# A change to a kernel

A Trainium2 kernel in Tile. Each change is traced through the code before it is run; then its result is given, and at the end why.

## The inputs

From the reference program:

~~~python
kernel_name = 'mk_seq_postln_d1_jaxref_r4_a0e41a'
_drawn_inputs = setup_inputs
def setup_inputs(seed: int=0):
    np.random.seed(seed)
    _w = jnp.asarray
    def _L0_attn_setup():
        import jax, jax.numpy as jnp
        import numpy as np
        D_MODEL, D_STATE, D_CONV, EXPAND = (256, 16, 4, 2)
        D_INNER = EXPAND * D_MODEL
        BATCH, SEQ = (2, 1024)
        key = jax.random.key(seed)
        ks = jax.random.split(key, 6)
        s = 0.02
        return {'input_tensor': jax.random.normal(ks[0], (BATCH, SEQ, D_MODEL), jnp.float32), 'W_in': jax.random.normal(ks[1], (D_MODEL, 2 * D_INNER), jnp.float32) * s, 'conv_w': jax.random.normal(ks[2], (D_INNER, 1, D_CONV), jnp.float32) * s, 'conv_b': jnp.zeros((D_INNER,), jnp.float32), 'W_x': jax.random.normal(ks[3], (D_INNER, 2 * D_STATE + 1), jnp.float32) * s, 'A_log': jnp.log(jnp.arange(1, D_STATE + 1, dtype=jnp.float32)), 'D_param': jnp.ones((D_INNER,), jnp.float32), 'W_out': jax.random.normal(ks[4], (D_INNER, D_MODEL), jnp.float32) * s}
    _L0_attn_in = _L0_attn_setup()
    def _L0_ffn_setup():
        import jax, jax.numpy as jnp
        import numpy as np
        D_MODEL, D_FF, N_EXP = (256, 1024, 8)
        key = jax.random.key(seed)
        ks = jax.random.split(key, 8)
        s = lambda fan_in: 1.0 / np.sqrt(fan_in)
        x = jax.random.normal(ks[0], (4, 512, D_MODEL), dtype=jnp.float32)
        Wr = jax.random.uniform(ks[1], (N_EXP, D_MODEL), jnp.float32, -s(D_MODEL), s(D_MODEL))
        br = jax.random.uniform(ks[2], (N_EXP,), jnp.float32, -s(D_MODEL), s(D_MODEL))
        W1 = jax.random.uniform(ks[3], (N_EXP, D_FF, D_MODEL), jnp.float32, -s(D_MODEL), s(D_MODEL))
        b1 = jax.random.uniform(ks[4], (N_EXP, D_FF), jnp.float32, -s(D_MODEL), s(D_MODEL))
        W2 = jax.random.uniform(ks[5], (N_EXP, D_MODEL, D_FF), jnp.float32, -s(D_FF), s(D_FF))
        b2 = jax.random.uniform(ks[6], (N_EXP, D_MODEL), jnp.float32, -s(D_FF), s(D_FF))
        return {'x': x, 'Wr': Wr, 'br': br, 'W1': W1, 'b1': b1, 'W2': W2, 'b2': b2}
    _L0_ffn_in = _L0_ffn_setup()
    _d = {'L0_attn_input_tensor': _L0_attn_in['input_tensor'], 'L0_attn_W_in': _L0_attn_in['W_in'], 'L0_attn_conv_w': _L0_attn_in['conv_w'], 'L0_attn_conv_b': _L0_attn_in['conv_b'], 'L0_attn_W_x': _L0_attn_in['W_x'], 'L0_attn_A_log': _L0_attn_in['A_log'], 'L0_attn_D_param': _L0_attn_in['D_param'], 'L0_attn_W_out': _L0_attn_in['W_out'], 'L0_ffn_Wr': _L0_ffn_in['Wr'], 'L0_ffn_br': _L0_ffn_in['br'], 'L0_ffn_W1': _L0_ffn_in['W1'], 'L0_ffn_b1': _L0_ffn_in['b1'], 'L0_ffn_W2': _L0_ffn_in['W2'], 'L0_ffn_b2': _L0_ffn_in['b2']}
    _x0 = _d['L0_attn_input_tensor']
    _d['L0_attn_input_tensor'] = jax.random.normal(jax.random.fold_in(jax.random.key(seed), 1), (1, 4096, 256), dtype=_x0.dtype)
    del _x0
    return _d
def setup_inputs(seed=0):
    import zlib
    import numpy as np
    out = dict(_drawn_inputs(seed))
    spreads = {'L0_attn_conv_b': (0.0, 0.354), 'L0_attn_D_param': (1.0, 0.6)}
    factors = {'L0_attn_W_in': 3.15,
     'L0_attn_conv_w': 8.0,
     'L0_attn_W_x': 8.0,
     'L0_attn_A_log': 8.0,
     'L0_attn_W_out': 2.937,
     'L0_ffn_b1': 4.035,
     'L0_ffn_b2': 3.17}
    for name, (base, spread) in spreads.items():
        noise = np.random.default_rng([zlib.crc32(name.encode()), seed]).standard_normal(out[name].shape)
        drawn = base * np.exp(spread * noise) if base else spread * noise
        out[name] = jnp.asarray(drawn.astype(out[name].dtype))
    for name, factor in factors.items():
        out[name] = (out[name] * factor).astype(out[name].dtype)
    return out
~~~

## The kernel

This version passes the check below.

~~~python
from contextlib import ExitStack
import concourse.bass as bass
import concourse.tile as tile
from concourse import mybir
from concourse._compat import with_exitstack
from concourse.masks import make_identity
F32 = mybir.dt.float32
I32 = mybir.dt.int32
BF16 = mybir.dt.bfloat16
F16 = mybir.dt.float16
AF = mybir.ActivationFunctionType
ALU = mybir.AluOpType
AX = mybir.AxisListType
PSUM = bass.MemoryType.PSUM
DRAM = bass.MemoryType.DRAM
P = 128
T, D = 4096, 256
DI, NS, KC = 512, 16, 4
NE, FF = 8, 1024
TB = 512
NB = T // TB
JT = TB // P
NT = T // P
DC = D // P
CC = DI // P
FC = FF // P
NSB = (T + NE * (P - 1)) // P
EARLY = {n: -(-(n * TB - NE * (P - 1)) // P) for n in (3, 5, 6)}
SURE = 37
WARM = 9
AHEAD = 2
SLOTS = 3
RUN = -(-(SURE - EARLY[6]) // SLOTS)
EPS = 1e-5
Q, H = 32, 64
OFF = 2 * NE * T
XW = 2 * NS + 1
O2 = DC * FF
OB = O2 + FC * D
OC = OB + FC
WROW = OC + D
RD, RB, RC = 0, 32, 64
NR = RC + NS
LOG_SERIES = (0.33333338, 0.19999444, 0.14308298, 0.1071537, 0.1214478)
@with_exitstack
def mamba_moe(
    ctx: ExitStack,
    tc: tile.TileContext,
    x: bass.AP,
    xT: bass.AP,
    W_in: bass.AP,
    W_x: bass.AP,
    W_out: bass.AP,
    W_outT: bass.AP,
    small: bass.AP,
    experts: bass.AP,
    out: bass.AP,
):
    nc = tc.nc
    ctx.enter_context(tc.manual_schedule(engines={mybir.EngineType.PE}))
    const = ctx.enter_context(tc.tile_pool(name="const", bufs=1))
    dram = ctx.enter_context(tc.tile_pool(name="dram", bufs=1, space=DRAM))
    ps = ctx.enter_context(tc.tile_pool(name="ps", bufs=3, space=PSUM))
    a2 = ctx.enter_context(tc.tile_pool(name="a2", bufs=2))
    a3 = ctx.enter_context(tc.tile_pool(name="a3", bufs=3))
    def bank(tag, name, bufs=None):
        return ps.tile([P, 512], F32, tag=tag, name=name, bufs=bufs)
    x1d = dram.tile([T + 1, D], F32, name="x1d")
    st = {}
    def load(i):
        xTb = a2.tile([P, 2, DC, TB // 2], F32, tag="xTb", name=f"xTb{i}")
        if i:
            nc.sync.dma_start(xTb, xT[i])
        xb = a2.tile([P, JT, D + NE], F32, tag="xb", name=f"xb{i}")
        st[i] = {"xTb": xTb, "xb": xb}
    def load_rows(i):
        nc.sync.dma_start(
            st[i]["xb"][:, :, 0:D], x[i * TB : (i + 1) * TB, :].rearrange("(j p) d -> p j d", p=P)
        )
    load(0)
    win = const.tile([P, 2 * CC, DC, P], F32, name="win")
    nc.sync.dma_start(st[0]["xTb"][:, 0], xT[0, :, 0])
    nc.scalar.dma_start(win[:, 0], W_in[:, 0])
    nc.scalar.dma_start(st[0]["xTb"][:, 1], xT[0, :, 1])
    nc.sync.dma_start(win[:, 1:CC], W_in[:, 1:CC])
    small_ones = const.tile([P, small.shape[1]], F32, name="small")
    nc.scalar.dma_start(small_ones, small)
    nc.sync.dma_start(win[:, CC:], W_in[:, CC:])
    parts, at = [], 0
    for n in (CC * KC, CC, CC, DC * NE, NE, 1):
        parts.append(small_ones[:, at : at + n])
        at += n
    cw, cb, dp, wrs, brb, al = parts
    cw = cw.rearrange("p (c k) -> p c k", k=KC)
    al = al[0:NS]
    wr = const.tile([P, DC, Q], F32, name="wr")
    nc.vector.memset(wr, 0.0)
    nc.vector.tensor_copy(wr[:, :, 0:NE], wrs.rearrange("p (c e) -> p c e", e=NE))
    wx = const.tile([P, CC, H], F32, name="wx")
    nc.vector.memset(wx, 0.0)
    wout = const.tile([P, CC, D + NE], F32, name="wout")
    nega = const.tile([NS, 1], F32, name="nega")
    def load_later():
        nc.sync.dma_start(wx[:, :, 0:XW], W_x.rearrange("(c p) n -> p c n", p=P))
        nc.sync.dma_start(woutT, W_outT.rearrange("(c p) n -> p c n", p=P))
        nc.sync.dma_start(wout[:, :, 0:D], W_out.rearrange("(c p) d -> p c d", p=P))
        nc.sync.dma_start(x1d[T : T + 1, :], lists[0:1, 0:D])
    ident = const.tile([P, P], F32, name="ident")
    make_identity(nc, ident)
    eps = const.tile([P, 1], F32, name="eps")
    nc.gpsimd.memset(eps, EPS)
    ones = const.tile([P, P], F32, name="ones")
    nc.gpsimd.memset(ones, 1.0)
    idle = bank("tr", "idle", 2)
    for n in range(WARM):
        nc.tensor.transpose(idle[:, n % 4 * P : (n % 4 + 1) * P], ident, ident)
    def iota(shape, pattern, base, channel, name, dtype=F32):
        t = const.tile(shape, dtype, name=name)
        nc.gpsimd.iota(
            t, pattern=pattern, base=base, channel_multiplier=channel,
            allow_small_or_imprecise_dtypes=True,
        )
        return t
    back = iota([P, NE], [[-1, NE]], NE, 0, "back")
    part = iota([P, 1], [[0, 1]], 0, 1, "part")
    LH = NE * T // P // P
    lrow = iota([P, LH * P], [[P, LH * P]], 0, 0, "lrow", BF16)
    lcol = iota([P, P], [[1, P]], 0, 0, "lcol", BF16)
    prow = iota([P, LH], [[P * P, LH]], 0, P, "prow")
    blockno = iota([P, NSB], [[P, NSB]], 0, 0, "blockno")
    blockoff = iota([P, NSB], [[P, NSB]], OFF, 0, "blockoff")
    code = const.tile([P, NT], F32, name="code")
    for base, at in ((1, 0), (-T // 2, NT // 2)):
        nc.gpsimd.iota(
            code[:, at : at + NT // 2], pattern=[[P, NT // 2]], base=base, channel_multiplier=1,
            allow_small_or_imprecise_dtypes=True,
        )
    lists = const.tile([P, LH * P], F32, name="lists")
    nc.gpsimd.memset(lists, 0.0)
    oneb = const.tile([P, P], BF16, name="oneb")
    nc.vector.tensor_copy(oneb, ones)
    trib = const.tile([P, P], BF16, name="trib")
    nc.gpsimd.affine_select(
        trib, oneb, pattern=[[1, P]], compare_op=ALU.is_gt, fill=0.0, base=0,
        channel_multiplier=-1,
    )
    sr = const.tile([P, JT, NR], F32, name="sr")
    nc.gpsimd.memset(sr, 0.0)
    ones8 = const.tile([P, NE], F32, name="ones8")
    nc.gpsimd.memset(ones8, 1.0)
    earlier = const.tile([P, NB + 1, NE], BF16, name="earlier")
    nc.gpsimd.iota(
        earlier[:, 0, :], pattern=[[T // P, NE]], base=0, channel_multiplier=0,
        allow_small_or_imprecise_dtypes=True,
    )
    def layernorm(pool, rows, n, done, name):
        mv = pool.tile([P, n, 2], F32, tag="mv", name=f"mv{name}")
        for j in range(n):
            st = pool.tile([P, 6], F32, tag="st", name=f"st{name}_{j}")
            nc.vector.bn_stats(st, rows[:, j, :])
            nc.vector.bn_aggr(mv[:, j, :], st)
        sd = pool.tile([P, n], F32, tag="sd", name=f"sd{name}")
        nc.scalar.activation(sd, mv[:, :, 1], AF.Sqrt, bias=eps)
        nc.vector.reciprocal(sd, sd)
        for j in range(n):
            nc.vector.tensor_scalar(
                done[:, j, :], rows[:, j, :], mv[:, j, 0:1], sd[:, j : j + 1],
                ALU.subtract, ALU.mult,
            )
    index, weights = {}, {}
    taken = iota([P, NE], [[T, NE]], 0, 0, "taken")
    held = []
    r1 = ctx.enter_context(tc.tile_pool(name="r1", bufs=1))
    def order(b0, b):
        if b0 == EARLY[6] and b < SURE - b0:
            b = b % SLOTS * RUN + b // SLOTS
        return slice(b, b + 1)
    def table(b0, nb, columns, rows, early):
        def small(tag, shape, dtype=F32):
            return r1.tile([P, *shape], dtype, tag=tag, name=f"{tag}{b0}")
        def wide(a):
            return a.unsqueeze(1).to_broadcast([P, nb, NE])
        pn = bank("tr", f"pn{b0}", 2)
        nc.tensor.matmul(
            pn[:, 0:NE], lhsT=oneb, rhs=earlier[:, columns, :], start=True, stop=True
        )
        up = small("up", [NE], I32)
        nc.vector.tensor_scalar(
            up, pn[:, 0:NE], 0.0 if early else float(P - 1), None, ALU.add
        )
        nc.vector.tensor_scalar(up, up, -P, None, ALU.bitwise_and)
        whole = small("whole", [NE])
        nc.vector.tensor_tensor(whole, up, taken, ALU.subtract)
        ends = small("ends", [NE])
        nc.vector.tensor_tensor_scan(ends, ones8, whole, 0.0, ALU.mult, ALU.add)
        starts = small("starts", [NE])
        nc.vector.tensor_tensor(starts, ends, whole, ALU.subtract)
        if not early:
            total = const.tile([1, 1], I32, name="total")
            nc.vector.tensor_copy(total, ends[0:1, NE - 1 : NE])
            held.append(total)
        shift = small("shift", [NE])
        nc.vector.scalar_tensor_tensor(shift, taken, -float(OFF), starts, ALU.add, ALU.subtract)
        number = blockno[:, 0:nb].unsqueeze(2).to_broadcast([P, nb, NE])
        past = small("past", [nb, NE])
        nc.vector.tensor_tensor(past, wide(ends), number, ALU.is_le)
        here = small("here", [nb, NE])
        nc.vector.tensor_tensor(here, wide(starts), number, ALU.is_le)
        nc.vector.tensor_tensor(here, here, past, ALU.subtract)
        nc.vector.tensor_tensor(here, here, wide(shift), ALU.mult)
        row = small("row", [nb])
        nc.vector.tensor_reduce(row, here, AX.X, ALU.add)
        nc.vector.tensor_tensor(row, row, blockoff[:, 0:nb], ALU.add)
        pick = small("pick", [LH, nb])
        for h in range(LH):
            nc.vector.tensor_scalar(pick[:, h, :], row, prow[:, h : h + 1], None, ALU.is_equal)
        eb = small("eb", [nb])
        nc.vector.tensor_reduce(eb, past, AX.X, ALU.add)
        nc.vector.tensor_scalar(eb, eb, float(P), None, ALU.mult)
        if not early:
            same = small("same", [nb])
            nc.vector.tensor_tensor(same[:, 1:nb], eb[:, 1:nb], eb[:, 0 : nb - 1], ALU.is_equal)
            nc.vector.memset(same[:, 0:nb:RUN], 0.0)
            nc.vector.scalar_tensor_tensor(eb, same, float(NE * P), eb, ALU.mult, ALU.add)
        widx = const.tile([P, nb], I32, name=f"widx{b0}")
        nc.vector.tensor_scalar(widx, eb, part, None, ALU.add)
        for b in range(nb):
            weights[b0 + b] = widx[:, order(b0, b)]
        if early:
            left = small("left", [NE])
            nc.vector.tensor_scalar(left, starts, -1.0, float(nb * P), ALU.mult, ALU.add)
            nc.vector.scalar_tensor_tensor(left, left, 0.0, whole, ALU.max, ALU.min)
            nc.vector.tensor_tensor(taken, taken, left, ALU.add)
        def lookup():
            pi = bank("tr", f"pi{b0}", 2)
            for h in range(LH):
                nc.tensor.matmul(
                    pi[:, 0:nb], lhsT=lists[:, h * P : (h + 1) * P], rhs=pick[:, h, :],
                    start=(h == 0), stop=(h == LH - 1),
                )
            codes = small("codes", [nb])
            nc.scalar.copy(codes, pi[:, 0:nb])
            half = small("half", [nb])
            nc.vector.tensor_scalar(half, codes, 0.0, -float(T + 1), ALU.is_gt, ALU.mult)
            tidx = const.tile([P, nb], I32, name=f"tidx{b0}")
            nc.vector.scalar_tensor_tensor(tidx, codes, float(T), half, ALU.add, ALU.add)
            for b in range(nb):
                index[b0 + b] = rows, tidx[:, order(b0, b)]
        return lookup
    m2 = ctx.enter_context(tc.tile_pool(name="m2", bufs=2))
    m3 = ctx.enter_context(tc.tile_pool(name="m3", bufs=3))
    held_weights = [const.tile([P, WROW], F32, name=f"we{n}") for n in range(SLOTS)]
    woutT = held_weights[-1][:, 0 : DC * DI].rearrange("p (c n) -> p c n", c=DC)
    def router_weights():
        pw = bank("tr", "pw", 2)
        for dc in range(DC):
            nc.tensor.matmul(
                pw[:, 0:NE], lhsT=ones, rhs=wr[:, dc, 0:NE], start=(dc == 0), stop=(dc == DC - 1)
            )
        mean = const.tile([P, NE], F32, name="mean")
        nc.vector.tensor_scalar(mean, pw[:, 0:NE], 1.0 / D, None, ALU.mult)
        nc.vector.tensor_tensor(
            wr[:, :, 0:NE], wr[:, :, 0:NE], mean.unsqueeze(1).to_broadcast([P, DC, NE]),
            ALU.subtract,
        )
    def router_behind(half):
        po = bank("tr", f"pwo{half}", 2)
        pov = po[:, 0 : CC * NE].rearrange("p (c e) -> p c e", e=NE)
        cs = slice(half * CC // 2, (half + 1) * CC // 2)
        for c in range(CC)[cs]:
            for dc in range(DC):
                nc.tensor.matmul(
                    pov[:, c, :], lhsT=woutT[:, dc, c * P : (c + 1) * P], rhs=wr[:, dc, 0:NE],
                    start=(dc == 0), stop=(dc == DC - 1),
                )
        nc.scalar.copy(wout[:, cs, D : D + NE], pov[:, cs, :])
    xgs, wes, turned, hid, last, open_, ys = {}, {}, {}, {}, {}, {}, {}
    current = 0
    def prefetch(b):
        for n in range(b, min(b + AHEAD, NSB - 1) + 1):
            if n in index and n not in xgs:
                xgs[n] = m3.tile([P, D], F32, tag="xg", name=f"xg{n}", bufs=4)
                nc.gpsimd.indirect_dma_start(
                    out=xgs[n], out_offset=None, in_=x1d[0 : index[n][0], :],
                    in_offset=bass.IndirectOffsetOnAxis(ap=index[n][1], axis=0),
                )
            if n in weights and n not in wes:
                wes[n] = held_weights[n % SLOTS]
                nc.gpsimd.indirect_dma_start(
                    out=wes[n][:, :], out_offset=None, in_=experts,
                    in_offset=bass.IndirectOffsetOnAxis(ap=weights[n], axis=0),
                    bounds_check=NE * P - 1, oob_is_err=False,
                )
    def turn(b):
        px = bank("tr", f"pg{b}", 2)
        for dc in range(DC):
            nc.tensor.transpose(
                px[:, dc * P : (dc + 1) * P], xgs[b][:, dc * P : (dc + 1) * P], ident
            )
        turned[b] = m2.tile([P, DC * P], F32, tag="xgT", name=f"xgT{b}")
        nc.vector.tensor_copy(turned[b], px[:, 0 : DC * P])
    def hidden(b, half):
        we, xgT = wes[b], turned[b]
        if half == 0:
            hid[b] = m2.tile([P, FC, P], F32, tag="hT", name=f"hT{b}")
        hT = hid[b]
        ph = bank("mm", f"ph{b}_{half}")
        fcs = range(half * FC // 2, (half + 1) * FC // 2)
        for n, fc in enumerate(fcs):
            for dc in range(DC):
                at = dc * FF + fc * P
                nc.tensor.matmul(
                    ph[:, n * P : (n + 1) * P], lhsT=we[:, at : at + P],
                    rhs=xgT[:, dc * P : (dc + 1) * P],
                    start=(dc == 0), stop=(dc == DC - 1),
                )
        for n, fc in enumerate(fcs):
            bias = we[:, OB + fc : OB + fc + 1]
            if half == 0:
                nc.scalar.activation(hT[:, fc, :], ph[:, n * P : (n + 1) * P], AF.Relu, bias=bias)
            else:
                last[b] = nc.vector.tensor_scalar(
                    hT[:, fc, :], ph[:, n * P : (n + 1) * P], bias, 0.0, ALU.add, ALU.max
                )
    def close(b, half):
        we, hT = wes[b], hid[b]
        if half == 0:
            open_[b] = bank("o", f"pe{b}")
        py = open_[b]
        for fc in range(half * FC // 2, (half + 1) * FC // 2):
            at = O2 + fc * D
            nc.tensor.matmul(
                py[:, 0:D], lhsT=hT[:, fc, :], rhs=we[:, at : at + D],
                start=(fc == 0), stop=(fc == FC - 1),
            )
        if half == 0 or b == SURE - 1:
            return
        finish(b)
    def finish(b):
        xg, we, py = xgs[b], wes[b], open_[b]
        xs = m2.tile([P, D], F32, tag="xs", name=f"xs{b}")
        with tc.issue_after(last[b].ins):
            nc.vector.tensor_tensor(xs, xg, we[:, OC : OC + D], ALU.add)
        r = m2.tile([P, 1, D], F32, tag="r", name=f"r{b}")
        nc.vector.tensor_tensor(r[:, 0, :], py[:, 0:D], xs, ALU.add)
        if b < SURE:
            ys[b] = m2.tile([P, 1, D], F32, tag="y", name=f"y{b}")
        layernorm(m2, r, 1, ys[b], f"m{b}")
    def scatter(b):
        moved = nc.gpsimd.indirect_dma_start(
            out=out, out_offset=bass.IndirectOffsetOnAxis(ap=index[b][1], axis=0),
            in_=ys[b][:, 0, :], in_offset=None, bounds_check=T - 1, oob_is_err=False,
        )
        tc.declare_no_dep(moved.ins, group="rows", reason="blocks have no row in common")
        tc.add_to_no_dep_group("rows", moved.ins)
    def blocks(*span):
        nonlocal current
        for b in range(*span):
            current = b
            prefetch(b)
            if 0 < b < SURE:
                scatter(b - 1)
            if b not in turned:
                turn(b)
            hidden(b, 0)
            yield
            hidden(b, 1)
            yield
            if b + 1 in xgs and b + 1 < SURE:
                turn(b + 1)
            close(b, 0)
            yield
            close(b, 1)
            yield
    quarters = blocks(0, SURE)
    def expert(n=1):
        for _ in range(n):
            next(quarters)
    def project(i, c):
        s = st[i]
        xTb = s["xTb"]
        if c == 0:
            if i == 0:
                s["xc"] = a2.tile([P, CC, KC - 1 + TB], F32, tag="xc", name="xc0")
                nc.gpsimd.memset(s["xc"][:, :, 0 : KC - 1], 0.0)
            s["cv"] = a3.tile([P, CC, TB], F32, tag="cv", name=f"cv{i}")
            s["sg"] = a3.tile([P, CC, TB], F32, tag="sg", name=f"sg{i}")
        xc, cv, sg = s["xc"], s["cv"], s["sg"]
        pm = bank("mm", f"pm{i}_{c}")
        for at in (slice(0, 1), slice(1, 2)) if i == c == 0 else (slice(0, 2),):
            for dc in range(DC):
                nc.tensor.matmul(
                    pm.rearrange("p (h t) -> p h t", h=2)[:, at], lhsT=win[:, c, dc, :],
                    rhs=xTb[:, at, dc, :], start=(dc == 0), stop=(dc == DC - 1),
                )
        if c >= CC:
            evicted = nc.scalar.activation(sg[:, c - CC, :], pm, AF.Silu)
        else:
            nc.scalar.copy(xc[:, c, KC - 1 :], pm)
            acc = a3.tile([P, TB], F32, tag="acc", name=f"acc{i}_{c}")
            evicted = nc.scalar.activation(
                acc, pm, AF.Identity, scale=cw[:, c, KC - 1 : KC], bias=cb[:, c : c + 1]
            )
            for k in range(KC - 1):
                nc.vector.scalar_tensor_tensor(
                    acc, xc[:, c, k : k + TB], cw[:, c, k : k + 1], acc, ALU.mult, ALU.add
                )
            s["acc", c] = acc
        if ("acc", c - 2) in s:
            with tc.issue_after(evicted.ins):
                nc.scalar.activation(cv[:, c - 2, :], s["acc", c - 2], AF.Silu)
        if c == CC and i + 1 < NB:
            after = st[i + 1]["xc"] = a2.tile(
                [P, CC, KC - 1 + TB], F32, tag="xc", name=f"xc{i + 1}"
            )
            nc.gpsimd.tensor_copy(after[:, :, 0 : KC - 1], xc[:, :, TB : TB + KC - 1])
    def gauge(i):
        s_, cv = st[i], st[i]["cv"]
        px = bank("tr", f"px{i}", 2)
        for c in range(CC):
            g = c % 2 * H
            nc.tensor.matmul(
                px[g : g + H, :], lhsT=wx[:, c, :], rhs=cv[:, c, :],
                start=(c < 2), stop=(c >= CC - 2), tile_position=(0, g),
            )
        s_["pxs"] = a2.tile([P, TB], F32, tag="pxs", name=f"pxs{i}", bufs=1)
        nc.scalar.copy(s_["pxs"], px)
    def gauge_out(i):
        s_ = st[i]
        px = bank("tr", f"pxo{i}", 2)
        for j in range(JT):
            at = slice(j * P, (j + 1) * P)
            nc.tensor.transpose(px[:, at], s_["pxs"][:, at], ident)
        pxv = px.rearrange("p (j h n) -> p j h n", h=P // H, n=H)
        def by_state(a):
            return a.unsqueeze(2).to_broadcast([P, JT, NS])
        xd = a2.tile([P, JT, XW], F32, tag="xd", name=f"xd{i}", bufs=1)
        parts = a2.tile([P, JT, 2, XW], F32, tag="parts", name=f"parts{i}", bufs=1)
        nc.scalar.copy(parts, pxv[:, :, :, 0:XW])
        nc.vector.tensor_tensor(xd, parts[:, :, 0, :], parts[:, :, 1, :], ALU.add)
        nc.scalar.copy(sr[:, :, RC : RC + NS], xd[:, :, 1 + NS : XW])
        x0 = xd[:, :, 0]
        e = a2.tile([P, JT], F32, tag="e", name=f"e{i}")
        nc.vector.scalar_tensor_tensor(e, x0, -1.0, x0, ALU.mult, ALU.min)
        grown = nc.scalar.activation(e, e, AF.Exp)
        if i == 0:
            with tc.issue_after(grown.ins):
                nc.scalar.activation(nega, al, AF.Exp)
            nc.vector.tensor_scalar(nega, nega, -1.0, None, ALU.mult)
        s = a2.tile([P, JT], F32, tag="s", name=f"s{i}")
        nc.vector.tensor_scalar(s, e, 2.0, None, ALU.add)
        nc.vector.reciprocal(s, s)
        nc.vector.tensor_tensor(s, s, e, ALU.mult)
        w = a2.tile([P, JT], F32, tag="w", name=f"w{i}")
        nc.vector.tensor_tensor(w, s, s, ALU.mult)
        q = a2.tile([P, JT], F32, tag="q", name=f"q{i}")
        nc.vector.tensor_scalar(q, w, LOG_SERIES[-1], None, ALU.mult)
        for a in LOG_SERIES[-2::-1]:
            nc.vector.scalar_tensor_tensor(q, q, a, w, ALU.add, ALU.mult)
        nc.vector.scalar_tensor_tensor(q, q, 1.0, s, ALU.add, ALU.mult)
        delta = a2.tile([P, JT], F32, tag="delta", name=f"delta{i}")
        nc.vector.tensor_scalar(delta, x0, 0.0, None, ALU.max)
        nc.vector.scalar_tensor_tensor(
            sr[:, :, RD : RD + NS], by_state(q), 2.0, by_state(delta), ALU.mult, ALU.add
        )
        nc.vector.tensor_tensor(
            sr[:, :, RB : RB + NS], xd[:, :, 1 : 1 + NS], sr[:, :, RD : RD + NS], ALU.mult
        )
    def scan(i):
        s_, cv = st[i], st[i]["cv"]
        hbefore = st[i - 1]["h"] if i else None
        pt = bank("tr", f"pt{i}", 2)
        for j in range(JT):
            nc.tensor.transpose(pt[0:NR, j * P : (j + 1) * P], sr[:, j, :], ident)
        dA = a2.tile([NS, TB], F32, tag="dA", name=f"dA{i}", bufs=1)
        nc.scalar.activation(dA, pt[RD : RD + NS, :], AF.Exp, scale=nega)
        dBx = a2.tile([NS, TB], F32, tag="dBx", name=f"dBx{i}", bufs=1)
        nc.vector.tensor_tensor(dBx, pt[RB : RB + NS, :], cv[0:NS, 0, :], ALU.mult)
        h = a2.tile([NS, TB], F32, tag="h", name=f"h{i}")
        nc.vector.tensor_tensor_scan(
            h, dA, dBx, 0.0 if hbefore is None else hbefore[:, TB - 1 : TB],
            ALU.mult, ALU.add,
        )
        hC = a2.tile([NS, TB], F32, tag="hC", name=f"hC{i}", bufs=1)
        nc.vector.tensor_tensor(hC, pt[RC : RC + NS, :], h, ALU.mult)
        s_["h"], s_["hC"] = h, hC
    def gate(i):
        cv, sg = st[i]["cv"], st[i]["sg"]
        py = bank("o", f"py{i}")
        nc.tensor.matmul(py, lhsT=ones[0:NS, :], rhs=st[i]["hC"], start=True, stop=True)
        for c in range(CC):
            nc.vector.scalar_tensor_tensor(
                cv[:, c, :], cv[:, c, :], dp[:, c : c + 1], py, ALU.mult, ALU.add
            )
            eng = nc.vector if c == CC - 1 or (c % 2 and i >= NB - 2) else nc.gpsimd
            eng.tensor_tensor(sg[:, c, :], cv[:, c, :], sg[:, c, :], ALU.mult)
    def look(i):
        prx = bank("tr", f"prx{i}", 2)
        n = TB // 2
        for dc in range(DC):
            for h in range(2):
                g = (2 * dc + h) * Q
                nc.tensor.matmul(
                    prx[g : g + Q, 0:n], lhsT=wr[:, dc, :],
                    rhs=st[i]["xTb"][:, h, dc, :], start=True, stop=True,
                    tile_position=(0, g),
                )
        st[i]["rx"] = a2.tile([P, n], F32, tag="rx", name=f"rx{i}")
        nc.scalar.copy(st[i]["rx"], prx[:, 0:n])
    def look_out(i):
        pf = bank("tr", f"pf{i}", 2)
        for s in range(2):
            at = slice(s * P, (s + 1) * P)
            nc.tensor.transpose(pf[:, at], st[i]["rx"][:, at], ident)
        pfv = pf[:, 0 : 2 * P].rearrange("p (s c h e) -> p s c h e", s=2, c=DC, h=2)
        beside = st[i]["xb"][:, :, D : D + NE].rearrange("p (h s) e -> p h s e", s=2)
        parts = a2.tile([P, 2, DC, 2, NE], F32, tag="rparts", name=f"rparts{i}", bufs=1)
        for s in range(2):
            nc.scalar.copy(parts[:, s], pfv[:, s, :, :, 0:NE])
        turned_parts = parts.rearrange("p s c h e -> p c h s e")
        nc.vector.tensor_tensor(beside, turned_parts[:, 0], turned_parts[:, 1], ALU.add)
    def project_out(i, j):
        s_, sg, xb = st[i], st[i]["sg"], st[i]["xb"]
        po = bank("o", f"po{i}_{j}")
        for c in range(CC):
            nc.tensor.matmul(
                po[:, 0 : D + NE], lhsT=sg[:, c, j * P : (j + 1) * P], rhs=wout[:, c, :],
                start=(c == 0), stop=(c == CC - 1),
            )
        nc.vector.tensor_tensor(xb[:, j, :], po[:, 0 : D + NE], xb[:, j, :], ALU.add)
        if j == 0:
            s_["mv"] = a2.tile([P, JT, 2], F32, tag="mva", name=f"mva{i}")
        sta = a2.tile([P, 6], F32, tag="sta", name=f"sta{i}_{j}")
        nc.vector.bn_stats(sta, xb[:, j, 0:D])
        nc.vector.bn_aggr(s_["mv"][:, j, :], sta)
        if j < JT - 1:
            return
        mv = s_["mv"]
        sd = s_["sd"] = a2.tile([P, JT], F32, tag="sda", name=f"sda{i}")
        nc.scalar.activation(sd, mv[:, :, 1], AF.Sqrt, bias=eps)
        nc.vector.reciprocal(sd, sd)
        nm = a2.tile([P, JT], F32, tag="nma", name=f"nma{i}")
        nc.vector.scalar_tensor_tensor(nm, mv[:, :, 0], -1.0, sd, ALU.mult, ALU.mult)
        x1 = a2.tile([P, JT, D], F32, tag="x1", name=f"x1{i}", bufs=1)
        for j in range(JT):
            nc.scalar.activation(
                x1[:, j, :], xb[:, j, 0:D], AF.Identity,
                scale=sd[:, j : j + 1], bias=nm[:, j : j + 1],
            )
        nc.sync.dma_start(
            x1d[i * TB : (i + 1) * TB, :].rearrange("(j p) d -> p j d", p=P), x1
        )
    def choose(i):
        sd = st[i]["sd"]
        def by_expert(a):
            return a.unsqueeze(2).to_broadcast([P, JT, NE])
        def by_token(a):
            return a.unsqueeze(1).to_broadcast([P, JT, NE])
        lg = a2.tile([P, JT, NE], F32, tag="lg", name=f"lg{i}")
        nc.vector.tensor_tensor(lg, st[i]["xb"][:, :, D : D + NE], by_expert(sd), ALU.mult)
        nc.vector.tensor_tensor(lg, lg, by_token(brb), ALU.add)
        best = a2.tile([P, JT], F32, tag="best", name=f"best{i}")
        nc.vector.tensor_reduce(best, lg, AX.X, ALU.max)
        nc.vector.tensor_tensor(lg, lg, by_expert(best), ALU.is_equal)
        nc.vector.tensor_tensor(lg, lg, by_token(back), ALU.mult)
        nc.vector.tensor_reduce(best, lg, AX.X, ALU.max)
        oh = a2.tile([P, JT, NE], BF16, tag="oh", name=f"oh{i}")
        nc.vector.tensor_tensor(oh, by_token(back), by_expert(best), ALU.is_equal)
        here = a2.tile([P, NE], F32, tag="here", name=f"here{i}")
        nc.vector.tensor_reduce(here, oh.rearrange("p j e -> p e j"), AX.X, ALU.add)
        nc.vector.tensor_tensor(earlier[:, i + 1, :], earlier[:, i, :], here, ALU.add)
        st[i]["oh"], st[i]["best"] = oh, best
    def rank(i):
        oh, best = st[i]["oh"], st[i]["best"]
        pr = bank("tr", f"pr{i}", 2)
        prv = pr[:, 0 : JT * NE]
        nc.tensor.matmul(
            prv, lhsT=trib, rhs=oh.rearrange("p j e -> p (j e)"), start=True, stop=False
        )
        ohr = oh.rearrange("p j e -> p (j e)")
        for n in range(JT - 1, 0, -1):
            nc.tensor.matmul(
                prv[:, n * NE :], lhsT=oneb, rhs=ohr[:, 0 : (JT - n) * NE], start=False, stop=False
            )
        nc.tensor.matmul(
            prv.rearrange("p (j e) -> p j e", e=NE), lhsT=oneb,
            rhs=earlier[:, i, :].unsqueeze(1).to_broadcast([P, JT, NE]), start=False, stop=True,
        )
        rk = a2.tile([P, JT, NE], F32, tag="rk", name=f"rk{i}")
        nc.scalar.copy(rk, prv.rearrange("p (j e) -> p j e", e=NE))
        nc.vector.tensor_tensor(rk, rk, oh, ALU.mult)
        nc.vector.tensor_reduce(best, rk, AX.X, ALU.add)
        at = a2.tile([P, JT], I32, tag="at", name=f"at{i}")
        nc.vector.tensor_copy(at, best)
        col = a2.tile([P, JT], I32, tag="col", name=f"col{i}")
        nc.vector.tensor_scalar(col, at, P - 1, None, ALU.bitwise_and)
        row = a2.tile([P, JT], F32, tag="row", name=f"row{i}")
        nc.vector.tensor_tensor(row, best, col, ALU.subtract)
        rowh = a2.tile([P, JT, LH * P], F16, tag="rowh", name=f"rowh{i}", bufs=1)
        colh = a2.tile([P, JT, P], F16, tag="colh", name=f"colh{i}", bufs=1)
        nc.vector.tensor_tensor(
            colh, lcol.unsqueeze(1).to_broadcast([P, JT, P]),
            col.unsqueeze(2).to_broadcast([P, JT, P]), ALU.is_equal,
        )
        for j in range(JT):
            (nc.vector if i >= NB - 3 else nc.gpsimd).tensor_scalar(
                rowh[:, j, :], lrow, row[:, j : j + 1],
                code[:, i * JT + j : i * JT + j + 1], ALU.is_equal, ALU.mult,
            )
        st[i]["rowh"], st[i]["colh"] = rowh, colh
    def place(i):
        rowh, colh = st[i]["rowh"], st[i]["colh"]
        pz = bank("tr", f"pz{i}", 2)
        for h in range(LH):
            for j in range(JT):
                nc.tensor.matmul(
                    pz[:, h * P : (h + 1) * P], lhsT=rowh[:, j, h * P : (h + 1) * P],
                    rhs=colh[:, j, :], start=(j == 0), stop=(j == JT - 1),
                )
        nc.vector.tensor_tensor(lists, lists, pz[:, 0 : LH * P], ALU.add)
    lookups = {}
    def blocks_of(i):
        done = len(weights)
        if i + 1 in EARLY:
            lookups[i] = table(done, EARLY[i + 1] - done, i + 1, (i + 1) * TB, True)
        elif i == NB - 1:
            lookups[i] = table(done, NSB - done, NB, T + 1, False)
        prefetch(current)
    def tokens_of(i):
        if i in lookups:
            lookups[i]()
            prefetch(current)
    def have(i):
        return 0 <= i < NB
    for k in range(NB):
        if have(k + 1):
            load(k + 1)
        if k == 0:
            load_later()
            load_rows(0)
        if have(k + 1):
            load_rows(k + 1)
        a, b, c = k - 1, k - 2, k - 3
        fill = {NB - 2: (0, 0, 0, 0, 0, 0, 0, 4), NB - 1: (1, 1, 2, 1, 1, 1, 1, 1)}.get(k, (0,) * 8)
        project(k, 0)
        if k == 2:
            router_behind(1)
        if have(b):
            gate(b)
        expert(fill[0])
        project(k, 1)
        if have(a):
            gauge(a)
        expert(fill[1])
        project(k, 2)
        if k == 0:
            router_weights()
        if have(c - 1):
            tokens_of(c - 1)
        expert(fill[2])
        project(k, 3)
        if have(a):
            gauge_out(a)
        if have(b):
            project_out(b, 0)
        expert(fill[3])
        project(k, 4)
        if k == 1:
            router_behind(0)
        if have(c):
            rank(c)
        if have(b):
            project_out(b, 1)
        expert(fill[4])
        project(k, 5)
        if have(c):
            blocks_of(c)
        look(k)
        if have(b):
            project_out(b, 2)
        expert(fill[5])
        project(k, 6)
        if have(a):
            look_out(a)
            scan(a)
        if have(b):
            project_out(b, 3)
            choose(b)
        expert(fill[6])
        if k == NB - 2:
            turn(0)
        project(k, 7)
        if have(c):
            place(c)
        expert(fill[7])
    a, b, c = NB - 1, NB - 2, NB - 3
    gate(b)
    gauge(a)
    expert(2)
    tokens_of(c - 1)
    gauge_out(a)
    expert(2)
    project_out(b, 0)
    expert()
    rank(c)
    project_out(b, 1)
    expert()
    blocks_of(c)
    project_out(b, 2)
    expert()
    look_out(a)
    scan(a)
    expert()
    project_out(b, 3)
    choose(b)
    expert()
    place(c)
    expert()
    gate(a)
    expert(2)
    tokens_of(c)
    expert(2)
    rank(b)
    project_out(a, 0)
    expert()
    project_out(a, 1)
    expert()
    project_out(a, 2)
    expert()
    place(b)
    project_out(a, 3)
    choose(a)
    expert(4)
    rank(a)
    expert(2)
    blocks_of(a)
    expert(3)
    place(a)
    expert(3)
    tokens_of(a)
    for _ in quarters:
        if current == SURE - 3 and len(held) == 1:
            held += nc.values_load_multi_w_load_instructions(
                held[0], min_val=0, max_val=NSB * P, bass_reorder=False
            )[1]
    done = a2.tile([P, NSB - SURE, D], F32, tag="xb", name="done")
    nc.vector.memset(done, 0.0)
    for b in range(SURE, NSB):
        ys[b] = done[:, b - SURE : b - SURE + 1, :]
    with tc.If(held[1] > (SURE - EARLY[6]) * P, preferred_fallthrough_block=False):
        for _ in blocks(SURE, NSB):
            pass
    for b in range(SURE, NSB):
        scatter(b)
    finish(SURE - 1)
    scatter(SURE - 1)
def kernel(**inputs):
    import concourse.bacc as bacc
    import numpy as np
    from concourse.bass_utils import run_bass_kernel_spmd
    def given(name):
        return np.asarray(inputs[name])
    x = given("L0_attn_input_tensor").reshape(T, D)
    w1 = given("L0_ffn_W1").reshape(NE, FF, DC, P).transpose(0, 3, 2, 1).reshape(NE * P, DC * FF)
    w2 = given("L0_ffn_W2").reshape(NE, D, FC, P).transpose(0, 3, 2, 1).reshape(NE * P, FC * D)
    b1 = given("L0_ffn_b1").reshape(NE, FC, P).transpose(0, 2, 1).reshape(NE * P, FC)
    b2 = np.broadcast_to(given("L0_ffn_b2")[:, None, :], (NE, P, D)).reshape(NE * P, D)
    small = [
        given("L0_attn_conv_w").reshape(CC, P, KC).transpose(1, 0, 2).reshape(P, CC * KC),
        given("L0_attn_conv_b").reshape(CC, P).T,
        given("L0_attn_D_param").reshape(CC, P).T,
        given("L0_ffn_Wr").reshape(NE, DC, P).transpose(2, 1, 0).reshape(P, DC * NE),
        np.broadcast_to(given("L0_ffn_br").reshape(1, NE), (P, NE)),
        np.resize(given("L0_attn_A_log"), (P, 1)),
    ]
    arrays = {
        "x": x,
        "xT": x.reshape(NB, 2, TB // 2, DC, P).transpose(0, 4, 1, 3, 2),
        "W_in": given("L0_attn_W_in").reshape(DC, P, 2 * CC, P).transpose(1, 2, 0, 3),
        "W_x": given("L0_attn_W_x"),
        "W_out": given("L0_attn_W_out"),
        "W_outT": given("L0_attn_W_out").T,
        "small": np.concatenate(small, axis=1),
        "experts": np.concatenate([w1, w2, b1, b2], axis=1),
    }
    arrays = {f"in_{k}": np.ascontiguousarray(v) for k, v in arrays.items()}
    nc = bacc.Bacc("TRN2", target_bir_lowering=False, num_devices=1)
    args = [
        nc.dram_tensor(k, v.shape, mybir.dt.from_np(v.dtype), kind="ExternalInput").ap()
        for k, v in arrays.items()
    ]
    args.append(nc.dram_tensor("out_0", (T, D), F32, kind="ExternalOutput").ap())
    with tile.TileContext(nc) as tc:
        mamba_moe(tc, *args)
    r = run_bass_kernel_spmd(nc, [arrays], core_ids=[0])
    return r.results[0]["out_0"].reshape(1, T, D)
~~~

## The check

Each version is built for the chip and then run in the instruction-level simulator with its race detector on. The run must end, and the outputs must be finite and agree with the reference within bounds. A version can fail by a data race, a semaphore race, a deadlock, NaN or inf, wrong values, a read of memory that it has not written, or a refusal by the build. The simulator fills memory that was never written with NaN and refuses most reads of bytes that still belong to an earlier tile. Tile gives a tile its slot at its first write; tiles of one tag take their slots in the order in which the code first writes them, while other ready work may be reordered; a deadlock over slots is found when the kernel is built. The race detector takes semaphore waits and drains, with what follows from them, as order. Queue order serves between TensorE's matmuls and transposes, except in the row-tile case below; on another engine it does not order a compute instruction's write after an earlier compute instruction's read, whatever the distance. It also counts as data races, when nothing orders them, two engines on one PSUM bank and 32-partition quadrant, reads included; two matmuls from different row tiles of one tiling mode into one bank and quadrant; and two Pool instructions in which different Q7 cores both read or both write the same 16 partitions, the cores being counted from each operand's start partition. A wait on an engine's compute instruction covers its earlier compute instructions. Most reads of SBUF or PSUM bytes last written under another tensor's name are refused, padding included.

## Change 1, to the kernel above

~~~diff
--- before.py
+++ after.py
@@ -153,11 +153,12 @@
         earlier[:, 0, :], pattern=[[T // P, NE]], base=0, channel_multiplier=0,
         allow_small_or_imprecise_dtypes=True,
     )
-    def layernorm(pool, rows, n, done, name):
+    def layernorm(pool, rows, n, done, name, pieces):
         mv = pool.tile([P, n, 2], F32, tag="mv", name=f"mv{name}")
         for j in range(n):
-            st = pool.tile([P, 6], F32, tag="st", name=f"st{name}_{j}")
-            nc.vector.bn_stats(st, rows[:, j, :])
+            st = pool.tile([P, len(pieces), 6], F32, tag="st", name=f"st{name}_{j}")
+            for k, cols in enumerate(pieces):
+                nc.vector.bn_stats(st[:, k, :], rows[:, j, cols])
             nc.vector.bn_aggr(mv[:, j, :], st)
         sd = pool.tile([P, n], F32, tag="sd", name=f"sd{name}")
         nc.scalar.activation(sd, mv[:, :, 1], AF.Sqrt, bias=eps)
@@ -322,30 +323,34 @@
                 last[b] = nc.vector.tensor_scalar(
                     hT[:, fc, :], ph[:, n * P : (n + 1) * P], bias, 0.0, ALU.add, ALU.max
                 )
+    def pieces(b):
+        n = 2 if b == SURE - 1 else 1
+        return [slice(k * D // n, (k + 1) * D // n) for k in range(n)]
     def close(b, half):
         we, hT = wes[b], hid[b]
         if half == 0:
-            open_[b] = bank("o", f"pe{b}")
-        py = open_[b]
-        for fc in range(half * FC // 2, (half + 1) * FC // 2):
-            at = O2 + fc * D
-            nc.tensor.matmul(
-                py[:, 0:D], lhsT=hT[:, fc, :], rhs=we[:, at : at + D],
-                start=(fc == 0), stop=(fc == FC - 1),
-            )
+            open_[b] = [bank("o", f"pe{b}_{cols.start}") for cols in pieces(b)]
+        for cols, py in zip(pieces(b), open_[b]):
+            for fc in range(half * FC // 2, (half + 1) * FC // 2):
+                at = O2 + fc * D
+                nc.tensor.matmul(
+                    py[:, cols], lhsT=hT[:, fc, :], rhs=we[:, at + cols.start : at + cols.stop],
+                    start=(fc == 0), stop=(fc == FC - 1),
+                )
         if half == 0 or b == SURE - 1:
             return
         finish(b)
     def finish(b):
-        xg, we, py = xgs[b], wes[b], open_[b]
+        xg, we = xgs[b], wes[b]
         xs = m2.tile([P, D], F32, tag="xs", name=f"xs{b}")
         with tc.issue_after(last[b].ins):
             nc.vector.tensor_tensor(xs, xg, we[:, OC : OC + D], ALU.add)
         r = m2.tile([P, 1, D], F32, tag="r", name=f"r{b}")
-        nc.vector.tensor_tensor(r[:, 0, :], py[:, 0:D], xs, ALU.add)
+        for cols, py in zip(pieces(b), open_[b]):
+            nc.vector.tensor_tensor(r[:, 0, cols], py[:, cols], xs[:, cols], ALU.add)
         if b < SURE:
             ys[b] = m2.tile([P, 1, D], F32, tag="y", name=f"y{b}")
-        layernorm(m2, r, 1, ys[b], f"m{b}")
+        layernorm(m2, r, 1, ys[b], f"m{b}", pieces(b))
     def scatter(b):
         moved = nc.gpsimd.indirect_dma_start(
             out=out, out_offset=bass.IndirectOffsetOnAxis(ap=index[b][1], axis=0),
~~~

### Trace

1. The hunks, in order.
- `layernorm` gains `pieces`. Tile `st` becomes `[P, len(pieces), 6]`, with one `bn_stats` per column range and one `bn_aggr` over the whole tile.
- New `pieces(b)` returns two slices for b = 36 and one otherwise.
- `close` gets a list of banks of tag "o" (names `pe{b}_{start}`), and its matmuls loop over pieces and then fc.
- `finish` adds per piece from each bank, and passes `pieces(b)` on.

2. Constants.
- NSB = 5112 // 128 = 39, SURE = 37, and D = 256.
- `pieces(36)` = [0:128, 128:256]. `pieces` of every other b = [0:256].
- The parameter `pieces` inside `layernorm` hides the outer function, but nothing in `layernorm` calls it. The only caller of `layernorm` is `finish`, which passes the sixth argument. `project_out` keeps its own `sta` code.

3. `close(b, 0)` for an ordinary block, b = 0.
- `open_[0]` = one bank, fc runs 0..3, output `py[:, 0:256]`, rhs `we[:, at : at + 256]`.
- `close(0, 1)` runs fc 4..7 with stop at 7. These are the same instructions as before, under the name `pe0_0`.

4. `close(36, ...)`.
- Half 0 writes bank X columns 0:128 for fc 0..3 from `we[:, at : at + 128]`. It then writes bank Y columns 128:256 for fc 0..3 from `we[:, at + 128 : at + 256]`.
- Half 1 repeats this with fc 4..7.
- Could Y's start wipe the open sum of X? The Trainium skill's PSUM page says that `first_mm` clears bits over the whole 2 KiB bank on the written quadrants, and only that bank. X and Y are separate tiles, each padded to a bank of its own. X's sum therefore survives, and each bank has exactly one start (fc 0) and one stop (fc 7).
- Highest rhs column: O2 + 7·256 + 256 = 4096 = OB, inside the w2 part.

5. PSUM space. "mm" has 3, "tr" has 2 and "o" has 3, which makes 8 banks. The tag's `bufs` does not change, so the space is the same. What changes is how many "o" tiles are live together.

6. Live "o" tiles around the end.
- `finish(35)` stands in `close(35, 1)`, so its read of `pe35_0` precedes block 36's matmuls in code and depends on none of them. The last `po`/`py` tiles are long read.
- `pe36_0` and `pe36_128` can take two slots, in the order of their `bank` calls and their first writes.
- Both stay held past the `tc.If`, because `finish(SURE - 1)` stands behind it and the adds that read them write `r36`, which in tag "r" comes after the body's `r37` and `r38`. One slot is left for the two blocks inside.

7. Does `pe38_0` deadlock?
- Inside the If, `close(37, 0)` first writes `pe37_0` in the third slot. `close(37, 1)` ends in `finish(37)`, where `r[:, 0, cols]` takes the add from it, and that is its last reader.
- That add needs the block 37 matmuls, `xs37` and the ReLU outputs. None of these waits for block 38.
- The PE order is the code's order: turn(38), hidden(38) twice, then `close(38, 0)`. The first write of `pe38_0` waits only for that add. No cycle forms.

8. Would a strict rotation hand `pe38_0` the slot of `pe36_0`, whose reader follows the If? That would be a cycle. But slots come from a free pool at first write, so the freed slot of `pe37_0` serves. Reuse inside the If is not new in kind: `ph37_0`, `ph37_1`, `ph38_0` and `ph38_1` are four "mm" tiles on three slots. The exposure lies only in which slot is chosen, and the free-pool rule answers it.

9. `finish(36)`.
- The adds read X columns 0:128 and Y columns 128:256, exactly the columns written. `xs[:, cols]` and `r[:, 0, cols]` are [P, 128] on both sides.
- Each add has one PSUM input and one SBUF input, which VectorE may take.
- Together they fill all 256 columns of `r` before the statistics read them.

10. Bank conflicts. When the If is not taken, VectorE may read X while TensorE still fills Y. These are different banks, so no collision arises. A read of X waits for X's own fc 7 matmul through the tile dependency. `pe37_0` and `pe38_0` use the third bank.

11. Statistics for b = 36.
- `st` is [P, 2, 6]; k = 0 covers columns 0:128 and k = 1 covers 128:256. All 12 values are written before `bn_aggr(mv[:, 0, :], st)`.
- Both halves have equal counts, and the aggregate combines count, mean and variance groups, so any weighting gives the 256-column mean, and the variance includes the spread between halves. The rounding differs only slightly.
- Other blocks pass [P, 1, 6], the same six values with a unit dimension. The Trainium skill does not say what rank the aggregate accepts. A multi-group input is its ordinary purpose, so a refusal is unlikely.

12. Same-engine order on VectorE. The `bn_stats` → `bn_aggr` pair is a read after write with no hand-made wait. Tile tracks the accesses of `st` and emits what is needed, both `bn_stats` instructions included. Slot reuse of "st" (bufs 2) follows the last `bn_aggr`, which Tile tracks too.

13. Space in SBUF, bytes per partition, padded to 32.
- const 72128, of which the three weight tiles take 52320.
- a2 58048, a3 55296, r1 2272.
- m2: 2048 + 8192 + 3·2048 + 64 + 64 + 128 = 16640, with "st" now 2·64 instead of 2·32.
- m3 4096.
- Sum: 208480, against about 208 KiB = 212992. The 64 added bytes fit.

14. Other tags across the If. `xg36`, `xg37` and `xg38` fit in 4 slots. `we` for 36, 37 and 38 are tiles 0, 1 and 2. "xs", "r", "mv" and "sd" are allocated as before. `ys[36]` still comes from `finish(36)` and is written whole before `scatter(36)`.

15. Weighing. No race, unwritten read or changed value was found. The riskiest new access is the first matmul into `pe38_0` while both block 36 banks stay held. It is closed by `finish(b)` at the end of `close(37, 1)`, which frees a slot in the free pool. A smaller risk is the rank of the `bn_aggr` input. The forecast is that the version passes.

Verdict before the run: it passes the check (chance of passing: 86 in 100).

### Result

The version deadlocked.

~~~text
DeadlockException: Deadlock detected!
Tile pe37_0_4628 (needed by I-4595, BassTileConditionalBlock from kernel.py::755) is waiting for a slot of tag 'o' of pool 'ps' (bufs=3); only 2 of that tag's slots are held (by pe36_0_4575, pe36_128_4576), but this control-flow block can't start until as many are free as its body uses.
If the tiles on a line above must be live at the same time, raise bufs= for their tag or give some of them another tag.
  line 798, in kernel: with tile.TileContext(nc) as tc:
~~~

## Trying a fix

The block `tc.If` starts only when as many "o" slots are free as its body uses. Its body opens two such tiles, `pe37_0` and `pe38_0`. The new list in `close` opens two for b = 36, `pe36_0` and `pe36_128`, and `finish(SURE - 1)` after the If keeps both held. So one of three is free; before the change two were. Steps 7 and 8 let `pe38_0` take the slot freed inside the body, but the demand is made at the block's start. More `bufs` does not fit: "mm", "tr" and "o" already fill eight banks, and the body also draws on "mm" and "tr". The repair can cut the body's demand to one slot: block 38 can write block 37's tile again, since `finish(37)` reads it first. That leaves the split banks of block 36 intact.

~~~diff
--- before.py
+++ after.py
@@ -330,5 +330,7 @@
         we, hT = wes[b], hid[b]
         if half == 0:
-            open_[b] = [bank("o", f"pe{b}_{cols.start}") for cols in pieces(b)]
+            open_[b] = open_[SURE] if b > SURE else [
+                bank("o", f"pe{b}_{cols.start}") for cols in pieces(b)
+            ]
         for cols, py in zip(pieces(b), open_[b]):
             for fc in range(half * FC // 2, (half + 1) * FC // 2):
~~~

The body now uses one "o" tile, and one slot is free. Block 38's first matmul must wait for block 37's add, a dependency Tile tracks on the shared tile; that add waits for nothing of block 38. The fc 0 matmul has start set, so the old sum is overwritten. What remains is a fault the deadlock hid, such as the two-group statistics or a race around the If; neither looks likely. Chance of passing: 90 in 100.

The patched version passed the check.

The run confirms that the builder accepts two held "o" slots plus one shared by blocks 37 and 38, and that the values stay right; the patched version was not run on a chip. The patch cures the deadlock and keeps the split of block 36. It gives up an overlap in the body: block 38's first matmul into the shared tile waits for block 37's add. Placing `finish(SURE - 1)` before the If is another place to mend, untried.

## Why change 1 failed

The deciding rule comes from the message: a control-flow block "can't start until as many are free as its body uses". The slots are demanded at entry, so a tile that is live across the `tc.If` and read only behind it takes from what the body may use. A wait at entry for a slot that only code which has to run behind the block frees can never end.

Before the change, block 36 held a single bank across the If, which left exactly the two that the body uses.

On a chip. The build stops while the instructions are being ordered, so no program exists and nothing reaches a chip.

The trace in hindsight. Step 7 went wrong, and step 8 sealed it. Step 6 had the facts: both banks "stay held past the `tc.If`" and "One slot is left for the two blocks inside." Step 7 then treated the body as ordinary code in which `finish(37)` frees a slot before `pe38_0` is written, and concluded "No cycle forms." Step 8's "The exposure lies only in which slot is chosen" repeats this, and step 15 does too with "It is closed by `finish(b)`". Step 10's last sentence, that `pe37_0` and `pe38_0` "use the third bank", rests on the same false assumption.

The printed code allowed the sum: 2 held + 2 used > 3, against 1 + 2 = 3 before. The patched version has 2 + 1 = 3.

Step 8's comparison with the four "mm" tiles on three slots did not carry over. No "mm" tile is held across the If with its reader behind it. How the builder counts that tag is not shown.

To carry over. When a change adds a tile whose last reader stands after a `tc.If`, add the slots of that tag held across the block to those its body uses, and compare the sum with `bufs`. A slot that one tile in the body frees for another should not be counted on to lower the need; writing one tile twice can lower it.
